# A change to a kernel

A Trainium2 kernel in raw Bass. Each change is traced through the code before it is run; then its result is given, and at the end why.

## The inputs

From the reference program:

~~~python
kernel_name = 'mk_sandwich_d1_jaxref_r4_f5bb2b'
~~~

The reference program's inputs, by name, type and shape:

~~~text
L0_attn_x: float32 [8, 512, 256]
L0_attn_Wqk_t: float32 [256, 256]
L0_attn_Wv_t: float32 [256, 256]
L0_attn_Wo_t: float32 [256, 256]
L0_attn_tau_t: float32 [16, 1, 1]
L0_attn_Wqk_c: float32 [256, 256]
L0_attn_Wv_c: float32 [256, 256]
L0_attn_Wo_c: float32 [256, 256]
L0_attn_tau_c: float32 [8, 1, 1]
L0_attn_ln1_w: float32 [256]
L0_attn_ln1_b: float32 [256]
L0_attn_ln2_w: float32 [256]
L0_attn_ln2_b: float32 [256]
L0_attn_gamma1: float32 [256]
L0_attn_gamma2: float32 [256]
L0_ffn_w_router: float32 [256, 8]
L0_ffn_w1: float32 [8, 256, 1024]
L0_ffn_b1: float32 [8, 1024]
L0_ffn_w2: float32 [8, 1024, 256]
L0_ffn_b2: float32 [8, 256]
~~~

## The kernel

This version passes the check below. Parts that the changes do not touch are left out, as marked.

~~~python
import math
import struct
from contextlib import ExitStack
import numpy as np
import concourse.bass as bass
from concourse import mybir
B, N, D = 8, 512, 256
H, DH = 16, 16
CH, CDH = 8, 32
NE, HID = 8, 1024
EPS = 1e-5
P = 128
C = N // P
KC = D // P
TOK = B * N
SUB = 256
HALVES = SUB // P
SUBTILES = (2 * TOK + NE * (SUB - 1)) // SUB
PAIRS = 2 * TOK // (2 * SUB)
SINGLES = SUBTILES - 2 * PAIRS
NUNITS = PAIRS + SINGLES
BLOCKS = HALVES * SUBTILES
STEPS_E = TOK // SUB
VE = 2 * NE
ROW = D + 4
W1ROW = (D + 1) * HID // P
W2ROW = HID * D // P + D
GROUPS = H // 4
SETS = 2 * GROUPS
UNITS = 4 * SETS
KA = 102
PRE_USES, POST_USES = 7, 22
BANK = POST_USES // 2
LOADS = 16 * 11
STORES = 16 * (H + 1)
CONST = {}
_at = 0
for _name, _width in [("ident", P), ("lower", P), ("ones", P), ("neg_half", P), ("indicator", 2 * H),
                      ("iota8", 4 * NE), ("region", 4 * NE), ("token", B * C), ("steps", NE * STEPS_E),
                      ("before", VE * VE), ("regions", VE), ("expert_steps", VE), ("unit", SUBTILES),
                      ("offset", SUBTILES), ("single", 3 * SINGLES), ("lane", 1), ("lanes", HALVES),
                      ("dump", BLOCKS)]:
    CONST[_name] = (_at, _width)
    _at += _width
NCONST = _at
VEC = {}
_at = 0
for _name, _width in [("gamma1", D), ("gamma2", D), ("tau_t", H), ("tau_c", 2), ("ln1_w", KC), ("ln1_b", KC),
                      ("ln2_w", KC), ("ln2_b", KC), ("router", KC * NE)]:
    VEC[_name] = (_at, _width)
    _at += _width
NVEC = _at
EARLY_AT = {9: ['norm1']}
PRE_AT = {0: ['xt0'], 1: ['xt1'], 2: ['qk0'], 3: ['qk1'], 7: ['sq'], 14: ['v0'], 15: ['v1']}
POST_AT = {2: ['residual'], 3: ['untok0'], 4: ['untok1', 'ontok'], 5: ['proj'], 7: ['x2t'], 8: ['qkc'], 9: ['gram', 'clear'], 10: ['dist'], 11: ['mix', 'weff'], 12: ['chan']}
LATE_AT = {1: ['z3t'], 2: ['logits'], 3: ['prefix']}
STEPS = [name for at in (EARLY_AT, PRE_AT, POST_AT, LATE_AT) for names in at.values() for name in names]
def schedule(eng, own):
    do = dict.fromkeys(STEPS + ["att", "att_end", "drain"], lambda *_: None)
    do.update(own)
    def body(b, par, att=True, early=False, pre=False, post=False, late=False, first=False):
        for pos in range(2 * SETS):
            if att:
                do["att"](b, par, pos, first)
            for flag, at, of, of_par in ((early, EARLY_AT, b + 2, par), (pre, PRE_AT, b + 1, 1 - par), (late, LATE_AT, b - 2, par),
                                         (post, POST_AT, b - 1, 1 - par)):
                for name in at.get(pos, []):
                    if flag:
                        do[name](of, of_par)
            if att:
                do["att_end"](b, par, pos, first)
    body(-2, 0, att=False, early=True)
    body(-1, 1, att=False, early=True, pre=True)
    body(0, 0, early=True, pre=True, first=True)
    body(1, 1, early=True, pre=True, post=True)
    with eng.Fori(0, B // 2 - 2) as lap:
        b = 2 * lap + 2
        body(b, 0, early=True, pre=True, post=True, late=True)
        body(b + 1, 1, early=True, pre=True, post=True, late=True)
    body(B - 2, 0, pre=True, post=True, late=True)
    body(B - 1, 1, post=True, late=True)
    do["drain"](B - 1, 1)
    body(B, 0, att=False, post=True, late=True)
    body(B + 1, 1, att=False, late=True)
def at_least(eng, sem, value):
    if not isinstance(value, int) or value > 0:
        eng.wait_ge(sem, value)
def wait_alone(eng, sem, value, spare):
    eng.wait_ge(sem, value)
    eng.sem_inc(spare, 1)
class Chain:
    def __init__(self, eng, sem, per):
        self.eng, self.sem, self.per, self.n, self.b = eng, sem, per, 0, 0
    def did(self, ins):
        ins.then_inc(self.sem, 1)
        self.n += 1
    def at(self, b):
        assert self.n in (0, self.per), (self.n, self.per)
        self.b, self.n = b, 0
    def wait(self, spare=None):
        self.eng.wait_ge(self.sem, self.b * self.per + self.n)
        if spare is not None:
            self.eng.sem_inc(spare, 1)
def program(nc, x, weights, vecs, consts, experts1, experts2, out):
    f32, bf16, i32, u32 = mybir.dt.float32, mybir.dt.bfloat16, mybir.dt.int32, mybir.dt.uint32
    ACT, ALU, AX = mybir.ActivationFunctionType, mybir.AluOpType, mybir.AxisListType
    ds = bass.ds
    IND = bass.IndirectOffsetOnAxis
    qs = nc.dram_tensor("q_parts", (KC, 3, DH, H // KC, N), bf16, kind="Internal").ap()
    ns = nc.dram_tensor("norm_parts", (3, H, N), bf16, kind="Internal").ap()
    rows = nc.dram_tensor("expert_rows", (NE * TOK, ROW), f32, kind="Internal").ap()
    ys = nc.dram_tensor("choice_rows", (2 * TOK + SUBTILES * SUB, D), f32, kind="Internal").ap()
    outer = ExitStack()
    with outer:
        def make(ctx):
            return (lambda n, s, d: ctx.enter_context(nc.sbuf_tensor(n, s, d)),
                    lambda n, s, d: ctx.enter_context(nc.psum_tensor(n, s, d)),
                    lambda n: ctx.enter_context(nc.semaphore(n)))
        sb, _, sem = make(outer)
        alone = sem("alone")
        X = sb("X", [P, B * C, D], f32)
        KT = sb("KT", [P, NCONST], f32)
        COUNT = sb("COUNT", [P, C + 1, NE], f32)
        RI = sb("RI", [P, SUBTILES, HALVES], i32)
        WI = sb("WI", [P, NUNITS], i32)
        OK = sb("OK", [P, SUBTILES, HALVES], f32)
        DUMP = sb("DUMP", [P, SUBTILES, HALVES], f32)
        FE = sb("FE", [P, SUBTILES], f32)
        def const(name):
            a, w = CONST[name]
            return KT[:, a:a + w]
        def rsqrt(v, chain, out_ap, var, y, t):
            chain.did(v.tensor_scalar(y.bitcast(i32), var.bitcast(i32), -0.5, 1597463007.0, ALU.mult, ALU.add))
            chain.wait()
            for n in range(3):
                chain.did(v.tensor_tensor(t, y, y, ALU.mult))
                chain.wait()
                chain.did(v.scalar_tensor_tensor(t, t, -0.5, var, ALU.mult, ALU.mult))
                chain.wait()
                chain.did(v.scalar_tensor_tensor(out_ap if n == 2 else y, t, 1.5, y, ALU.add, ALU.mult))
                chain.wait()
        def stats(v, chain, src, st, mv, var, signal):
            v.sem_inc(alone, 1)
            for c in range(C):
                chain.did(v.bn_stats(st[:, c, :], src(c)))
            chain.wait(alone)
            for c in range(C):
                chain.did(v.bn_aggr(mv[:, c, :], st[:, c, :]))
            chain.wait()
            v.tensor_scalar_add(var, mv[:, :, 1], EPS).then_inc(signal, 1)
        STATS = 2 * C
        mix = ExitStack()
        with mix:
            sb, pb, sem = make(mix)
            W = sb("W", [P, 6, KC, D], f32)
            wqk, wv, wo, wqkc, wvt, woc = range(6)
            VV = sb("VV", [P, NVEC], f32)
            MU = sb("MU", [P, B * C], f32)
            RS = sb("RS", [P, B * C], f32)
            ST = sb("ST", [P, C, 6], f32)
            MV = sb("MV", [P, C, 2], f32)
            SM = sb("SM", [P, 4, 2, C], f32)
            Z1 = sb("Z1", [P, C, D], f32)
            XT = sb("XT", [P, KC, N], f32)
            QF = sb("QF", [P, KC, N], f32)
            QR = sb("QR", [P, KC, N], f32)
            QP = sb("QP", [P, KC, 3, N], bf16)
            SQ = sb("SQ", [P, KC, N], f32)
            NF = sb("NF", [H, 2, N], f32)
            NP = sb("NP", [H, 3, N], bf16)
            OPA = sb("OPA", [KA, 2, 8 * N], bf16)
            OPB = sb("OPB", [KA, 2, 8 * N], bf16)
            VA = sb("VA", [P, 2, C, H, 32], f32)
            E = sb("E", [P, 2, 4, 2, N], f32)
            OT = sb("OT", [P, GROUPS, N], f32)
            ON = sb("ON", [P, C, D], f32)
            REC = sb("REC", [P, C, H], f32)
            OTN = sb("OTN", [P, KC, N], f32)
            ST2 = sb("ST2", [P, C, 6], f32)
            MV2 = sb("MV2", [P, C, 2], f32)
            SM2 = sb("SM2", [P, 6, C], f32)
            X1 = sb("X1", [P, C, D], f32)
            Z2, X2T, QC, Z3T = ON, OTN, ON, OTN
            GS = sb("GS", [P, 2, P], f32)
            DG = sb("DG", [P, 2, P], f32)
            L = sb("L", [P, 2, CDH], f32)
            LX = sb("LX", [P, 2, CDH], f32)
            LS = sb("LS", [P, 4, 2], f32)
            AT = sb("AT", [P, 2, P], f32)
            MB = sb("MB", [P, KC, D], f32)
            WE = sb("WE", [P, KC, D], f32)
            PAY = sb("PAY", [P, C, ROW], f32)
            ZERO = sb("ZERO", [P, C * ROW], f32)
            LG = sb("LG", [P, C, NE], f32)
            PR = sb("PR", [P, C, NE], f32)
            R4 = sb("R4", [P, 3, C], f32)
            TOP = sb("TOP", [P, C, NE], f32)
            TI = sb("TI", [P, C, NE], u32)
            TF = sb("TF", [P, C, NE], f32)
            OH = sb("OH", [P, 3, C, NE], f32)
            PX = sb("PX", [P, 2, C, NE], f32)
            RK = sb("RK", [P, 3, C, NE], f32)
            SF = sb("SF", [P, 2, C], f32)
            SLOT = sb("SLOT", [P, 2, C], i32)
            PS = pb("PS", [P, 2, 2, N], f32)
            PO = pb("PO", [P, N], f32)
            PA = pb("PA", [P, N], f32)
            PB = pb("PB", [P, 2, N], f32)
            def vec(name):
                a, w = VEC[name]
                return VV[:, a:a + w]
            x_loaded, v_loaded, w_loaded, x_rest = sem("x_loaded"), sem("v_loaded"), sem("w_loaded"), sem("x_rest")
            setup_done, setup_pool, early_links = sem("setup_done"), sem("setup_pool"), sem("early_links")
            pre_links, post_links = sem("pre_links"), sem("post_links")
            z1_ready, rs_ready = sem("z1_ready"), sem("rs_ready")
            qf_ready, sq_ready, qp_ready, np_ready = sem("qf_ready"), sem("sq_ready"), sem("qp_ready"), sem("np_ready")
            pre_full, pre_free = sem("pre_full"), sem("pre_free")
            post_full = sem("post_full")
            post_free = [sem("post_free0"), sem("post_free1")]
            q_written = sem("q_written")
            op_loaded = [sem("op_loaded0"), sem("op_loaded1")]
            s_full, e_ready, pv_done, po_read = sem("s_full"), sem("e_ready"), sem("pv_done"), sem("po_read")
            on_ready, otn_ready, z2_ready, x2t_ready = sem("on_ready"), sem("otn_ready"), sem("z2_ready"), sem("x2t_ready")
            qc_ready, dg_ready, l_ready, lx_ready, at_ready = (sem("qc_ready"), sem("dg_ready"), sem("l_ready"),
                                                              sem("lx_ready"), sem("at_ready"))
            mb_ready, we_ready, z3_ready, z3t_ready = sem("mb_ready"), sem("we_ready"), sem("z3_ready"), sem("z3t_ready")
            lg_ready, pr_ready, oh_ready, slot_ready = sem("lg_ready"), sem("pr_ready"), sem("oh_ready"), sem("slot_ready")
            table_links = sem("table_links")
            rows_clear, x1_ready, x1_links = sem("rows_clear"), sem("x1_ready"), sem("x1_links")
            half_ready = sem("half_ready")
            sent, rows_free = sem("sent"), sem("rows_free")
            HALF = sb("HALF", [P, 2, C], f32)
            WARM = sb("WARM", [P, C], f32)
            var1_ready, root1_ready = sem("var1_ready"), sem("root1_ready")
            var2_ready, root2_ready = sem("var2_ready"), sem("root2_ready")
            def emptied(eng, b, j):
                eng.wait_ge(post_free[j % 2], BANK * b + j // 2 + 2)
            def operand(tile, m):
                return tile[:, m, :].rearrange("p (h n) -> p h n", h=H // KC)
            def load_keys(eng, m):
                a, v = operand(OPA, m), qs[m].rearrange("k d h n -> (k d) h n")
                for at, parts in ((0, 3), (3, 2), (5, 1)):
                    eng.dma_start(a[DH * at:DH * (at + parts)], v[0:DH * parts]).then_inc(op_loaded[m], 16)
                eng.dma_start(a[6 * DH:6 * DH + 3], ns[:, 8 * m:8 * m + 8, :]).then_inc(op_loaded[m], 16)
            def load_queries(eng, m):
                o = operand(OPB, m)
                for at, part in ((5, 2), (4, 1), (3, 1), (2, 0), (1, 0), (0, 0)):
                    eng.dma_start(o[DH * at:DH * at + DH], qs[m][part]).then_inc(op_loaded[m], 16)
                eng.dma_start(o[6 * DH + 3:6 * DH + 6], ns[:, 8 * m:8 * m + 8, :]).then_inc(op_loaded[m], 16)
            def bank(b, j):
                if isinstance(b, int) and b == 0 and j in (1, 2):
                    return PB[:, j - 1, :]
                return PA[:, :]
            block = mix.enter_context(nc.Block())
            @block.sync
            def _(sp):
                xv = x.rearrange("(b p c) e -> b p c e", p=P, c=C)
                sp.dma_start(X[:, 0:C, :], xv[0]).then_inc(x_loaded, 16)
                sp.dma_start(VV[:, :], vecs).then_inc(v_loaded, 16)
                sp.dma_start(KT[:, :], consts).then_inc(v_loaded, 16)
                sp.dma_start(W[:, :, :, :], weights.rearrange("p (w k n) -> p w k n", w=6, k=KC)).then_inc(w_loaded, 16)
                for b in range(1, B):
                    sp.dma_start(X[:, C * b:C * b + C, :], xv[b]).then_inc(x_rest, 16)
                sp.wait_ge(setup_pool, 6)
                def store(b, m):
                    wait_alone(sp, qp_ready, KC * b + m + 1, alone)
                    at_least(sp, op_loaded[m], LOADS * b)
                    for h in range(H // KC):
                        sp.dma_start(qs[m][:, :, h, :].rearrange("x d n -> d x n"), QP[DH * h:DH * h + DH, m, :, :]
                                     ).then_inc(q_written, 16)
                def store_norms(b):
                    at_least(sp, np_ready, b + 1)
                    sp.dma_start(ns.rearrange("x h n -> h x n"), NP[:, :, :]).then_inc(q_written, 16)
                def load(b, m):
                    wait_alone(sp, q_written, STORES * (b + 1), alone)
                    at_least(sp, s_full, UNITS * b - UNITS // 2 * (1 - m))
                    load_keys(sp, m)
                    if not (isinstance(b, int) and b == 0):
                        load_queries(sp, m)
                def att(b, par, pos, first):
                    if pos == 0:
                        load(b, 1)
                do = {"att": att}
                def clear(b, par):
                    at_least(sp, rows_free, b + 1)
                    sp.dma_start(rows.rearrange("(e b p r) f -> b p e (r f)", e=NE, b=B, p=P)[ds(b, 1)]
                                 .rearrange("a p e f -> (a p) e f"),
                                 ZERO[:, :].unsqueeze(1).to_broadcast([P, NE, C * ROW])).then_inc(rows_clear, 16)
                do["clear"] = clear
                def sq(b, par):
                    store(b, 0)
                    store(b, 1)
                    store_norms(b)
                    load(b, 0)
                do["sq"] = sq
                schedule(sp, do)
            @block.gpsimd
            def _(pool):
                g = nc.gpsimd
                pool.sem_inc(rows_free, 1)
                two_ones = struct.unpack("<f", struct.pack("<I", 0x3F803F80))[0]
                g.memset(HALF[:, :, :], -0.5).then_inc(half_ready, 1)
                pool.wait_ge(half_ready, 1)
                g.memset(OPA[6 * DH:KA, :, :].bitcast(f32), two_ones).then_inc(setup_pool, 1)
                def rest_of_setup():
                    pool.wait_ge(z1_ready, 1)
                    pool.wait_ge(setup_pool, 1)
                    g.memset(OPB[6 * DH:KA, :, :].bitcast(f32), two_ones).then_inc(setup_pool, 1)
                    pool.wait_ge(setup_pool, 2)
                    g.memset(VA[:, :, :, :, :], 1.0).then_inc(setup_pool, 1)
                    g.memset(AT[:, :, :], 0.0).then_inc(setup_pool, 1)
                    g.memset(ZERO[:, :], 0.0).then_inc(setup_pool, 1)
                    g.memset(COUNT[:, :, :], 0.0).then_inc(setup_pool, 1)
                do = {}
                def qk(m):
                    def step(b, par):
                        pool.wait_ge(qf_ready, KC * b + m + 1)
                        g.tensor_tensor(SQ[:, m, :], QF[:, m, :], QF[:, m, :], ALU.mult).then_inc(sq_ready, 1)
                    return step
                do["qk0"], do["qk1"] = qk(0), qk(1)
                def residual(b, par):
                    at_least(pool, z3_ready, b)
                    mus, rss = SM2[:, 4, :], SM2[:, 5, :]
                    pool.wait_ge(rs_ready, b + 1)
                    g.tensor_copy(mus, MU[:, ds(C * b, C)]).then_inc(x1_links, 1)
                    g.tensor_copy(rss, RS[:, ds(C * b, C)]).then_inc(x1_links, 1)
                    pool.wait_ge(x1_links, 2 * b + 2)
                    g.tensor_tensor(X1[:, :, :], X[:, ds(C * b, C), :], mus.unsqueeze(2).to_broadcast([P, C, D]), ALU.subtract
                                    ).then_inc(x1_ready, 1)
                    pool.wait_ge(x1_ready, 2 * b + 1)
                    g.tensor_tensor(X1[:, :, :], X1[:, :, :], rss.unsqueeze(2).to_broadcast([P, C, D]), ALU.mult
                                    ).then_inc(x1_ready, 1)
                do["residual"] = residual
                def prefix(b, par):
                    pool.wait_ge(rows_clear, 16 * (b + 1))
                    wait_alone(pool, slot_ready, b + 1, alone)
                    for c in range(C):
                        for k in range(2):
                            g.indirect_dma_start(out=rows, out_offset=IND(ap=SLOT[:, k, c:c + 1], axis=0),
                                                 in_=PAY[:, c, :], in_offset=None).then_inc(sent, 16)
                    pool.wait_ge(sent, 16 * 2 * C * (b + 1))
                    pool.sem_inc(rows_free, 1)
                do["prefix"] = prefix
                def norm1(b, par):
                    if isinstance(b, int) and b == 0:
                        pool.wait_ge(setup_pool, 1)
                    pool.wait_ge(var1_ready, b + 1)
                    g.tensor_tensor(SM[:, 3, :, :], SM[:, 0, :, :], HALF[:, 0:2, :], ALU.pow).then_inc(root1_ready, 1)
                    if isinstance(b, int) and b == 0:
                        rest_of_setup()
                do["norm1"] = norm1
                def root(b, n):
                    pool.wait_ge(var2_ready, 3 * b + n + 1)
                    g.tensor_tensor(SM2[:, 3, :], SM2[:, 0, :], HALF[:, 0, :], ALU.pow).then_inc(root2_ready, 1)
                def proj(b, par):
                    root(b, 0)
                do["proj"] = proj
                def chan(b, par):
                    root(b, 1)
                    root(b, 2)
                do["chan"] = chan
                schedule(pool, do)
            @block.scalar
            def _(act):
                a = nc.scalar
                act.wait_ge(half_ready, 1)
                a.activation(WARM[:, :], HALF[:, 0, :], ACT.Exp)
                act.wait_ge(v_loaded, 32)
                do = {}
                def take(b, j):
                    act.wait_ge(pre_full, PRE_USES * b + j + 1)
                def takep(b, j):
                    act.wait_ge(post_full, POST_USES * b + j + 1)
                    return PB[:, j % 2, :]
                def affine(dst, src, w, bias):
                    return a.activation(dst, src, ACT.Identity, scale=w, bias=bias)
                def xt(k):
                    def step(b, par):
                        take(b, k)
                        affine(XT[:, k, :], bank(b, k), vec("ln1_w")[:, k:k + 1], vec("ln1_b")[:, k:k + 1]).then_inc(pre_free, 1)
                    return step
                do["xt0"], do["xt1"] = xt(0), xt(1)
                def qk(m):
                    def step(b, par):
                        take(b, 2 + m)
                        at_least(act, sq_ready, KC * b)
                        at_least(act, qp_ready, KC * b)
                        at_least(act, q_written, STORES * b)
                        a.copy(QF[:, m, :], bank(b, 2 + m)).then_inc(qf_ready, 1)
                        a.copy(QP[:, m, 0, :], bank(b, 2 + m)).then_inc(pre_free, 1)
                    return step
                do["qk0"], do["qk1"] = qk(0), qk(1)
                def vv(i):
                    def step(b, par):
                        take(b, 5 + i)
                        at_least(act, pv_done, SETS * (b - 1))
                        if isinstance(b, int) and b == 0:
                            act.wait_ge(setup_pool, 6)
                        a.copy(VA[:, par, 2 * i:2 * i + 2, :, 0:DH],
                               PA[:, :].rearrange("p (c h d) -> p c h d", c=2, h=H)).then_inc(pre_free, 1)
                    return step
                do["v0"], do["v1"] = vv(0), vv(1)
                def sq(b, par):
                    if isinstance(b, int) and b == 0:
                        act.wait_ge(q_written, STORES)
                        act.wait_ge(setup_pool, 6)
                        for m in range(KC):
                            load_queries(act, m)
                do["sq"] = sq
                def ontok(b, par):
                    for m in range(KC):
                        a.copy(OTN[:, m, :], takep(b, 4 + m)).then_inc(post_free[m], 1)
                do["ontok"] = ontok
                def x2t(b, par):
                    for k in range(KC):
                        affine(X2T[:, k, :], takep(b, 8 + k), vec("ln2_w")[:, k:k + 1], vec("ln2_b")[:, k:k + 1]
                               ).then_inc(post_free[k], 1)
                do["x2t"] = x2t
                def qkc(b, par):
                    for i in range(2):
                        a.copy(QC[:, 2 * i:2 * i + 2, :], takep(b, 10 + i).rearrange("p (c e) -> p c e", c=2)
                               ).then_inc(post_free[i], 1)
                do["qkc"] = qkc
                def mixc(b, par):
                    a.copy(MB[:, :, :], takep(b, 14).rearrange("p (k e) -> p k e", k=2)).then_inc(post_free[0], 1)
                do["mix"] = mixc
                def weff(b, par):
                    a.copy(WE[:, :, :], takep(b, 15).rearrange("p (k e) -> p k e", k=2)).then_inc(post_free[1], 1)
                do["weff"] = weff
                def z3t(b, par):
                    for k in range(KC):
                        a.copy(Z3T[:, k, :], takep(b, 18 + k)).then_inc(post_free[k], 1)
                do["z3t"] = z3t
                def att(b, par, pos, first):
                    s = pos // 2
                    if first and pos == 0:
                        act.wait_ge(setup_done, 1)
                    if pos % 2 == 0:
                        at_least(act, pv_done, SETS * b + s - 1)
                    for i in range(2):
                        h = 2 * (pos % 2) + i
                        u = 4 * s + h
                        act.wait_ge(s_full, UNITS * b + u + 1)
                        a.activation(E[:, s % 2, h, :, :], PS[:, u % 2, :, :], ACT.Exp,
                                     scale=vec("tau_t")[:, 4 * (s // 2) + h:4 * (s // 2) + h + 1]).then_inc(e_ready, 1)
                do["att"] = att
                def evacuate(b, g):
                    act.wait_ge(pv_done, SETS * b + 2 * g + 2)
                    if g == 0:
                        at_least(act, post_full, POST_USES * (b - 1) + C)
                    a.copy(OT[:, g, :], PO[:, :]).then_inc(po_read, 1)
                def att_end(b, par, pos, first):
                    if pos % 4 == 1:
                        if pos > 1:
                            evacuate(b, pos // 4 - 1)
                        elif not first:
                            evacuate(b - 1, GROUPS - 1)
                do["att_end"] = att_end
                do["drain"] = lambda b, par: evacuate(b, GROUPS - 1)
                def dist(b, par):
                    act.wait_ge(l_ready, b + 1)
                    for k in range(2):
                        a.activation(LX[:, k, :], L[:, k, :], ACT.Exp, bias=LS[:, 1, k:k + 1],
                                     accum_out=LS[:, 2, k:k + 1]).then_inc(lx_ready, 1)
                do["dist"] = dist
                def logits(b, par):
                    act.wait_ge(lg_ready, b + 1)
                    a.activation(PR[:, :, :], LG[:, :, :], ACT.Exp).then_inc(pr_ready, 1)
                do["logits"] = logits
                schedule(act, do)
            @block.vector
            def _(dve):
# ... lines 473 to 475 left out
                def scales():
                    dve.wait_ge(v_loaded, 32)
                    dve.wait_ge(w_loaded, 16)
                    v.tensor_scalar_mul(vec("tau_t"), vec("tau_t"), 2.0 / math.sqrt(DH))
                    v.tensor_scalar_mul(vec("tau_c"), vec("tau_c"), 2.0 / math.sqrt(N))
                    for k in range(KC):
                        v.tensor_tensor(W[:, wo, k, :], W[:, wo, k, :], vec("gamma1"), ALU.mult)
                        last = v.tensor_tensor(W[:, woc, k, :], W[:, woc, k, :], vec("gamma2"), ALU.mult)
                    last.then_inc(setup_done, 1)
                    dve.wait_ge(setup_done, 1)
                    dve.wait_ge(setup_pool, 6)
# ... lines 487 to 489 left out
                def take(b, j):
                    dve.wait_ge(pre_full, PRE_USES * b + j + 1)
                def takep(b, j):
                    dve.wait_ge(post_full, POST_USES * b + j + 1)
                    return PB[:, j % 2, :]
                def xs(b, c, n=1):
                    return X[:, ds(C * b + c, n), :]
# ... lines 497 to 525 left out
                def qk(m):
                    def step(b, par):
                        if m == 0:
                            pre.at(b)
                        dve.wait_ge(pre_free, PRE_USES * b + 3 + m)
                        pre.did(v.tensor_tensor(QR[:, m, :], QF[:, m, :], QP[:, m, 0, :], ALU.subtract))
                        pre.wait()
                        pre.did(v.tensor_copy(QP[:, m, 1, :], QR[:, m, :]))
                        pre.wait()
                        v.tensor_tensor(QP[:, m, 2, :], QR[:, m, :], QP[:, m, 1, :], ALU.subtract).then_inc(qp_ready, 1)
                    return step
                do["qk0"], do["qk1"] = qk(0), qk(1)
                def sq(b, par):
                    take(b, 4)
                    v.tensor_copy(NF[:, 0, :], PA[0:H, :]).then_inc(pre_free, 1)
                    dve.wait_ge(pre_free, PRE_USES * b + 5)
                    pre.did(v.tensor_copy(NP[:, 0, :], NF[:, 0, :]))
                    pre.wait()
                    pre.did(v.tensor_tensor(NF[:, 1, :], NF[:, 0, :], NP[:, 0, :], ALU.subtract))
                    pre.wait()
                    pre.did(v.tensor_copy(NP[:, 1, :], NF[:, 1, :]))
                    pre.wait()
                    v.tensor_tensor(NP[:, 2, :], NF[:, 1, :], NP[:, 1, :], ALU.subtract).then_inc(np_ready, 1)
                do["sq"] = sq
                def untok(half):
                    def step(b, par):
                        if half == 0:
                            post.at(b)
                        for c in (2 * half, 2 * half + 1):
                            ps = takep(b, c).rearrange("p (h e) -> p h e", e=32)
                            post.did(v.reciprocal(REC[:, c, :], ps[:, :, DH]))
                            post.wait()
                            v.tensor_tensor(ON[:, c, :].rearrange("p (h e) -> p h e", e=DH), ps[:, :, 0:DH],
                                            REC[:, c, :].unsqueeze(2).to_broadcast([P, H, DH]), ALU.mult).then_inc(post_free[c % 2], 1)
                    return step
                do["untok0"], do["untok1"] = untok(0), untok(1)
                def stats2(b, n, src):
                    var, r = SM2[:, 0, :], SM2[:, 3, :]
                    stats(v, post, src, ST2, MV2, var, var2_ready)
                    dve.wait_ge(root2_ready, 3 * b + n + 1)
                    return MV2, r
                def proj(b, par):
                    dve.wait_ge(x1_ready, 2 * (b + 1))
                    dve.sem_inc(alone, 1)
                    for i in range(2):
                        v.tensor_tensor(X1[:, 2 * i:2 * i + 2, :], takep(b, 6 + i).rearrange("p (c e) -> p c e", c=2),
                                        X1[:, 2 * i:2 * i + 2, :], ALU.add).then_inc(post_free[i], 1)
                    emptied(dve, b, 6)
                    emptied(dve, b, 7)
                    mv, r = stats2(b, 0, lambda c: X1[:, c, :])
                    for c in range(C):
                        i = v.tensor_scalar(Z2[:, c, :], X1[:, c, :], mv[:, c, 0:1], r[:, c:c + 1], ALU.subtract, ALU.mult)
                    i.then_inc(z2_ready, 1)
                do["proj"] = proj
                def gram(b, par):
                    v.tensor_copy(GS[:, :, :], takep(b, 12)[:, 0:2 * P].rearrange("p (k e) -> p k e", k=2)).then_inc(post_free[0], 1)
                    emptied(dve, b, 12)
                    v.tensor_tensor(DG[:, :, :], GS[:, :, :], const("ident").unsqueeze(1).to_broadcast([P, 2, P]),
                                    ALU.mult).then_inc(dg_ready, 1)
# ... lines 585 to 602 left out
                def mixc(b, par):
                    dve.wait_ge(lx_ready, 2 * b + 2)
                    post.did(v.reciprocal(LS[:, 3, :], LS[:, 2, :]))
                    post.wait()
                    for k in range(2):
                        post.did(v.tensor_scalar_mul(LX[:, k, :], LX[:, k, :], LS[:, 3, k:k + 1]))
                    post.wait()
                    for q in range(4):
                        r = slice(CDH * q, CDH * q + CDH)
                        i = v.tensor_copy(AT[r, :, r], LX[r, :, :])
                    i.then_inc(at_ready, 1)
# ... lines 614 to 632 left out
                def bc(ap):
                    return ap.unsqueeze(2).to_broadcast([P, C, NE])
# ... lines 635 to 694 left out
                def give(b, j):
                    if isinstance(b, int) and b == 0 and j < 4:
                        at_least(pe, pre_free, KC if j >= KC else 0)
                    else:
                        at_least(pe, pre_free, PRE_USES * b + j)
                    return bank(b, j)
                def givep(b, j):
                    pe.wait_ge(post_free[j % 2], BANK * b + j // 2 + 1)
                    return PB[:, j % 2, :]
# ... lines 704 to 733 left out
                def att_end(b, par, pos, first):
                    if pos > 1:
                        pv(b, par, pos // 2 - 1, pos % 2)
                    elif not first:
                        pv(b - 1, 1 - par, SETS - 1, pos % 2)
                do["att_end"] = att_end
                def drain(b, par):
                    pv(b, par, SETS - 1, 0)
                    pv(b, par, SETS - 1, 1)
                do["drain"] = drain
                def xt(k):
                    def step(b, par):
                        pe.wait_ge(z1_ready, b + 1)
                        ps = give(b, k)
                        for c in range(C):
                            i = t.transpose(ps[:, c * P:c * P + P], Z1[:, c, k * P:k * P + P], ident)
                        i.then_inc(pre_full, 1)
                    return step
                do["xt0"], do["xt1"] = xt(0), xt(1)
                def qk(m):
                    def step(b, par):
                        ps = give(b, 2 + m)
                        if isinstance(b, int) and b == 0:
                            pe.wait_ge(w_loaded, 16)
                        for k in range(KC):
                            i = t.matmul(ps[:, :], W[:, wqk, k, m * P:m * P + P], XT[:, k, :], start=(k == 0), stop=(k == KC - 1))
                        i.then_inc(pre_full, 1)
                    return step
                do["qk0"], do["qk1"] = qk(0), qk(1)
                def sq(b, par):
                    ps = give(b, 4)
                    for m in range(KC):
                        pe.wait_ge(sq_ready, KC * b + m + 1)
                        i = t.matmul(ps[0:H, :], const("indicator")[:, H * m:H * m + H], SQ[:, m, :], start=(m == 0), stop=(m == KC - 1))
                    i.then_inc(pre_full, 1)
                do["sq"] = sq
                def vv(i):
                    def step(b, par):
                        ps = give(b, 5 + i)
                        for c in range(2):
                            for k in range(KC):
                                cc = 2 * i + c
                                ins = t.matmul(ps[:, c * D:c * D + D], XT[:, k, cc * P:cc * P + P], W[:, wv, k, :],
                                               start=(k == 0), stop=(k == KC - 1))
                        ins.then_inc(pre_full, 1)
                    return step
                do["v0"], do["v1"] = vv(0), vv(1)
                def untok(half):
                    def step(b, par):
                        pe.wait_ge(po_read, GROUPS * (b + 1))
                        for c in (2 * half, 2 * half + 1):
                            ps = givep(b, c)
                            for g in range(GROUPS):
                                i = t.transpose(ps[:, g * P:g * P + P], OT[:, g, c * P:c * P + P], ident)
                            i.then_inc(post_full, 1)
                    return step
                do["untok0"], do["untok1"] = untok(0), untok(1)
                def ontok(b, par):
                    emptied(pe, b, 2)
                    emptied(pe, b, 3)
                    for m in range(KC):
                        ps = givep(b, 4 + m)
                        for c in range(C):
                            i = t.transpose(ps[:, c * P:c * P + P], ON[:, c, m * P:m * P + P], ident)
                        i.then_inc(post_full, 1)
                do["ontok"] = ontok
                def rows_times(b, j, lhs, rhs):
                    for i in range(2):
                        ps = givep(b, j + i)
                        for c in range(2):
                            for k in range(KC):
                                cc = 2 * i + c
                                ins = t.matmul(ps[:, c * D:c * D + D], lhs[:, k, cc * P:cc * P + P], rhs(k),
                                               start=(k == 0), stop=(k == KC - 1))
                        ins.then_inc(post_full, 1)
                def proj(b, par):
                    if isinstance(b, int) and b == 0:
                        pe.wait_ge(setup_done, 1)
                    emptied(pe, b, 4)
                    emptied(pe, b, 5)
                    rows_times(b, 6, OTN, lambda k: W[:, wo, k, :])
                do["proj"] = proj
                def x2t(b, par):
                    pe.wait_ge(z2_ready, b + 1)
                    for k in range(KC):
                        ps = givep(b, 8 + k)
                        for c in range(C):
                            i = t.transpose(ps[:, c * P:c * P + P], Z2[:, c, k * P:k * P + P], ident)
                        i.then_inc(post_full, 1)
                do["x2t"] = x2t
                def qkc(b, par):
                    emptied(pe, b, 8)
                    emptied(pe, b, 9)
                    rows_times(b, 10, X2T, lambda k: W[:, wqkc, k, :])
                do["qkc"] = qkc
                def gram(b, par):
                    emptied(pe, b, 10)
                    emptied(pe, b, 11)
                    ps = givep(b, 12)
                    for k in range(2):
                        for c in range(C):
                            i = t.matmul(ps[:, k * P:k * P + P], QC[:, c, k * P:k * P + P], QC[:, c, k * P:k * P + P],
                                         start=(c == 0), stop=(c == C - 1))
                    i.then_inc(post_full, 1)
                do["gram"] = gram
                def dist(b, par):
                    pe.wait_ge(dg_ready, b + 1)
                    ps = givep(b, 13)
                    for k in range(2):
                        t.matmul(ps[:, k * P:k * P + P], DG[:, k, :], const("neg_half"), start=True, stop=False)
                        i = t.matmul(ps[:, k * P:k * P + P], const("neg_half"), DG[:, k, :], start=False, stop=True)
                    i.then_inc(post_full, 1)
                do["dist"] = dist
                def mixc(b, par):
                    pe.wait_ge(at_ready, b + 1)
                    ps = givep(b, 14)
                    for k in range(2):
                        i = t.matmul(ps[:, k * D:k * D + D], AT[:, k, :], W[:, woc, k, :], start=True, stop=True)
                    i.then_inc(post_full, 1)
                do["mix"] = mixc
                def weff(b, par):
                    emptied(pe, b, 14)
                    ps = givep(b, 15)
                    for m in range(KC):
                        for k in range(KC):
                            i = t.matmul(ps[:, m * D:m * D + D], W[:, wvt, k, m * P:m * P + P], MB[:, k, :],
                                         start=(k == 0), stop=(k == KC - 1))
                    i.then_inc(post_full, 1)
                do["weff"] = weff
                def chan(b, par):
                    emptied(pe, b, 15)
                    rows_times(b, 16, X2T, lambda k: WE[:, k, :])
                do["chan"] = chan
                def z3t(b, par):
                    pe.wait_ge(z3_ready, b + 1)
                    for k in range(KC):
                        ps = givep(b, 18 + k)
                        for c in range(C):
                            i = t.transpose(ps[:, c * P:c * P + P], PAY[:, c, k * P:k * P + P], ident)
                        i.then_inc(post_full, 1)
                do["z3t"] = z3t
                def logits(b, par):
                    emptied(pe, b, 18)
                    emptied(pe, b, 19)
                    ps = givep(b, 20)
                    for c in range(C):
                        for k in range(KC):
                            i = t.matmul(ps[:, c * NE:c * NE + NE], Z3T[:, k, c * P:c * P + P], vec("router")[:, k * NE:k * NE + NE],
                                         start=(k == 0), stop=(k == KC - 1))
                    i.then_inc(post_full, 1)
                do["logits"] = logits
                def prefix(b, par):
                    pe.wait_ge(oh_ready, b + 1)
                    ps = givep(b, 21)
                    sel = OH[:, 2, :, :].rearrange("p c e -> p (c e)")
                    t.matmul(ps[:, 0:C * NE], const("lower"), sel, start=True, stop=True)
                    t.matmul(ps[:, C * NE:2 * C * NE], const("ones"), sel, start=True, stop=True).then_inc(post_full, 1)
# ... lines 891 to 894 left out
def blocks_of(t):
    return 2 * HALVES if t < PAIRS else HALVES
def first_block(t):
    return sum(blocks_of(u) for u in range(t))
def groups_of(t):
    return HID // P if t < PAIRS else HID // P // 2
def first_group(t):
    return sum(groups_of(u) for u in range(t))
def subtile_of(t):
    return first_block(t) // HALVES
def fill_tables(nc, dve, table_links, COUNT, const, free, tables):
    v, ALU, AX = nc.vector, mybir.AluOpType, mybir.AxisListType
    RI, WI, OK, DUMP, FE = tables
    S, at = SUBTILES, [0]
    def take(*shape):
        n = math.prod(shape)
        at[0] += n
        flat = free[:, at[0] - n:at[0]]
        if len(shape) == 1:
            return flat
        if len(shape) == 2:
            return flat.rearrange("p (a b) -> p a b", a=shape[0])
        return flat.rearrange("p (a b c) -> p a b c", a=shape[0], b=shape[1])
    linked = [0]
    def link(i):
        linked[0] += 1
        i.then_inc(table_links, 1)
        dve.wait_ge(table_links, linked[0])
# ... lines 923 to 980 left out
def stage2(nc, make, tables, const, alone, rows, ys, experts1, experts2):
    f32, f32r, i32 = mybir.dt.float32, mybir.dt.float32r, mybir.dt.int32
    ACT, ALU = mybir.ActivationFunctionType, mybir.AluOpType
    IND = bass.IndirectOffsetOnAxis
    RI, WI, OK, DUMP, FE = tables
    HC = HID // P
    PIECES = 4
    PIECE = KC * HID // PIECES
    PIECE_ORDER = (0, 2, 1, 3)
    BANKS = 4
    WIDE = 2 * SUB
    TB = 2 * HALVES
    assert KC * HID == HC * D
    ctx = ExitStack()
    with ctx:
        sb, pb, sem = make(ctx)
        XG = sb("XG", [P, 2, TB, ROW], f32)
# ... lines 998 to 1000 left out
        BW = sb("BW", [P, TB, D], f32)
        W1P = sb("W1P", [P, 2, KC * HID], f32r)
        W2P = sb("W2P", [P, 2, HC * D], f32r)
        XP = sb("XP", [P, 2, KC, WIDE], f32r)
        HP = sb("HP", [P, 2, HC * WIDE], f32r)
        Y = sb("Y", [P, 2, TB, D], f32)
        G = sb("G", [P, 2, TB], f32)
        NT = sb("NT", [P, 4, TB], f32)
        DI = sb("DI", [P, 2, TB], i32)
        PT = pb("PT", [P, KC, WIDE], f32)
        PH = pb("PH", [P, BANKS, WIDE], f32)
        PY = pb("PY", [P, TB, D], f32)
# ... lines 1013 to 1021 left out
        NOTES = 6
        block = ctx.enter_context(nc.Block())
        def turn_blocks(t):
            return sum(blocks_of(u) for u in range(t % 2, t + 1, 2))
        def piece(tile, q):
            return tile[:, q * PIECE:(q + 1) * PIECE]
        def region(part, j):
            return HP[:, part, j * WIDE:(j + 1) * WIDE]
        def chunks_per_group(t):
            return HC // groups_of(t)
        def width(t):
            return blocks_of(t) * P
        def chunk_free(t, c):
            return first_group(t) + c // chunks_per_group(t) + 1
        @block.sync
        def _(sp):
            for t in range(NUNITS):
                row = nc.sync.value_load(WI[0:1, t:t + 1], min_val=0, max_val=(NE - 1) * P)
                if t >= 2:
                    sp.wait_ge(b1_ready, t - 1)
                    sp.wait_ge(w1_lo, PIECES * (t - 1))
                sp.dma_start(WG1[:, t % 2, :], experts1[bass.ds(row, P), :]).then_inc(w1_loaded[t % 2], 16)
                if t >= 2:
                    sp.wait_ge(b2_ready, t - 1)
                    sp.wait_ge(w2_lo, PIECES * (t - 1))
                sp.dma_start(WG2[:, t % 2, :], experts2[bass.ds(row, P), :]).then_inc(w2_loaded[t % 2], 16)
        @block.gpsimd
        def _(pool):
            g = nc.gpsimd
            def gather_rows(t):
                if t >= 2:
                    pool.wait_ge(xt_full, t - 1)
                    pool.wait_ge(g_ready, t - 1)
                for i in range(blocks_of(t)):
                    b = first_block(t) + i
                    g.indirect_dma_start(out=XG[:, t % 2, i, :], out_offset=None, in_=rows,
                                         in_offset=IND(ap=RI[:, b // HALVES, b % HALVES:b % HALVES + 1], axis=0)
                                         ).then_inc(x_gathered[t % 2], 16)
            def send(t):
                pool.wait_ge(y_ready, first_block(t + 1))
                for i in range(blocks_of(t)):
                    g.indirect_dma_start(out=ys, out_offset=IND(ap=DI[:, t % 2, i:i + 1], axis=0),
                                         in_=Y[:, t % 2, i, :], in_offset=None).then_inc(y_sent[t % 2], 16)
            def weigh_bias(t):
                n = blocks_of(t)
                pool.wait_ge(g_ready, t + 1)
                pool.wait_ge(w2_loaded[t % 2], 16 * (t // 2 + 1))
                g.tensor_tensor(BW[:, 0:n, :], WG2[:, t % 2, HC * D:].unsqueeze(1).to_broadcast([P, n, D]),
                                G[:, t % 2, 0:n].unsqueeze(2).to_broadcast([P, n, D]), ALU.mult).then_inc(b2_ready, 1)
# ... lines 1071 to 1121 left out
            def result(t, i):
                if i == 0:
                    dve.wait_ge(y_region, first_group(t + 1))
                    dve.wait_ge(b2_ready, t + 1)
                    if t >= 2:
                        dve.wait_ge(y_sent[t % 2], 16 * turn_blocks(t - 2))
                v.scalar_tensor_tensor(Y[:, t % 2, i, :], PY[:, i, :], G[:, t % 2, i:i + 1], BW[:, i, :], ALU.mult, ALU.add
                                       ).then_inc(y_ready, 1)
# ... lines 1130 to 1161 left out
            def hidden(t):
                for j in range(groups_of(t)):
                    u = first_group(t) + j
                    dve.wait_ge(h_hi, u + 1)
                    v.tensor_tensor(region(1, j), PH[:, u % BANKS, :], region(0, j).bitcast(f32), ALU.subtract
                                    ).then_inc(h_lo, 1)
                    if t >= 1 and j < blocks_of(t - 1):
                        result(t - 1, j)
# ... lines 1170 to 1199 left out
            def turn(t):
                pe.wait_ge(x_gathered[t % 2], 16 * turn_blocks(t))
                if t >= 1:
                    pe.wait_ge(x_lo, t)
                for k in range(KC):
                    for i in range(blocks_of(t)):
                        last = m.transpose(PT[:, k, i * P:i * P + P], XG[:, t % 2, i, k * P:k * P + P], const("ident"))
                last.then_inc(xt_full, 1)
# ... lines 1208 to 1231 left out
def stage3(nc, make, X, rsqrt, ys, out):
    f32 = mybir.dt.float32
    ACT, ALU = mybir.ActivationFunctionType, mybir.AluOpType
    STEPS3 = B // 2
    CC = 2 * C
    ctx = ExitStack()
    with ctx:
        sb, pb, sem = make(ctx)
        YC = sb("YC", [P, 2, 2, 2, C * D], f32)
        S = sb("S", [P, 2, CC, D], f32)
        T = sb("T", [P, 2, CC, D], f32)
        O = sb("O", [P, 2, CC, D], f32)
        ST = sb("STF", [P, CC, 6], f32)
        MV = sb("MVF", [P, CC, 2], f32)
        SM = sb("SMF", [P, 3, CC], f32)
        R = sb("RF3", [P, 2, 2, CC], f32)
# ... lines 1248 to 1254 left out
        @block.sync
        def _(sp):
            for i in range(STEPS3):
                at_least(sp, summed, 2 * (i - 1))
                for h in range(2):
                    sp.dma_start(YC[:, i % 2, h, :, :], yv[2 * i + h]).then_inc(loaded[i % 2][h], 16)
        @block.gpsimd
        def _(pool):
            for i in range(STEPS3):
                at_least(pool, normed, CC * (i - 1))
                for h in range(2):
                    pool.wait_ge(loaded[i % 2][h], 16 * (i // 2 + 1))
                    y = YC[:, i % 2, h, :, :].rearrange("p k (c e) -> p k c e", c=C)
                    nc.gpsimd.tensor_tensor(S[:, i % 2, C * h:C * h + C, :], y[:, 0], y[:, 1], ALU.add).then_inc(summed, 1)
# ... lines 1269 to 1273 left out
            def add(i):
                at_least(dve, stored[i % 2], 32 * (i // 2))
                for h in range(2):
                    dve.wait_ge(normed, CC * i + C * h + C)
                    b = 2 * i + h
                    v.tensor_tensor(O[:, i % 2, C * h:C * h + C, :], T[:, i % 2, C * h:C * h + C, :],
                                    X[:, C * b:C * b + C, :], ALU.add).then_inc(added, 1)
# ... lines 1281 to 1302 left out
            def store(i):
                for h in range(2):
                    act.wait_ge(added, 2 * i + h + 1)
                    act.dma_start(ov[2 * i + h], O[:, i % 2, C * h:C * h + C, :].rearrange("p c e -> p (c e)")
                                  ).then_inc(stored[i % 2], 16)
# ... lines 1308 to 1318 left out
def constants():
    a = np.zeros((P, NCONST), np.float32)
    def put(name, value):
        at, w = CONST[name]
        a[:, at:at + w] = np.broadcast_to(value, (P, w))
# ... lines 1324 to 1327 left out
    put("neg_half", np.where(p // CDH == q // CDH, -0.5, 0))
    put("indicator", np.concatenate([np.where(8 * m + p // DH == np.arange(H), -0.5, 0) for m in range(KC)], 1))
    put("iota8", np.tile(np.arange(NE), C))
    put("region", np.tile(np.arange(NE) * TOK, C))
    put("token", (np.arange(B)[None, :, None] * N + p[:, :, None] * C + np.arange(C)).reshape(P, -1))
    put("steps", np.tile(np.arange(STEPS_E) * SUB, NE))
# ... lines 1334 to 1344 left out
def kernel(**inputs):
# ... lines 1346 to 1348 left out
    def cols(v, n):
        return v.reshape(n, P).T
    def square(w):
        return w.reshape(KC, P, D).transpose(1, 0, 2).reshape(P, KC * D)
    def by_partition(w):
        return w.reshape(NE, -1, P, w.shape[-1]).transpose(0, 2, 1, 3).reshape(NE * P, -1)
# ... lines 1355 to 1373 left out
    aps = [nc.dram_tensor(k, v.shape, mybir.dt.from_np(v.dtype), kind="ExternalInput").ap() for k, v in arrays.items()]
    out = nc.dram_tensor("out", (TOK, D), mybir.dt.float32, kind="ExternalOutput").ap()
# ... lines 1376 to 1379 left out
~~~

## The check

Each version is built for the chip and then run in the instruction-level simulator with its race detector on. The run must end, and the outputs must be finite and agree with the reference within bounds. A version can fail by a data race, a semaphore race, a deadlock, NaN or inf, wrong values, a read of memory that it has not written, or a refusal by the build. The simulator fills memory that was never written with NaN and refuses most reads of bytes that still belong to an earlier tile.

## Change 1, to the kernel above

~~~diff
--- before.py
+++ after.py
@@ -32,7 +32,7 @@
 PRE_USES, POST_USES = 7, 22
 BANK = POST_USES // 2
 LOADS = 16 * 11
-STORES = 16 * (H + 1)
+STORES = 16 * (3 * KC + 1)
 CONST = {}
 _at = 0
 for _name, _width in [("ident", P), ("lower", P), ("ones", P), ("neg_half", P), ("indicator", 2 * H),
@@ -265,9 +265,8 @@
                 def store(b, m):
                     wait_alone(sp, qp_ready, KC * b + m + 1, alone)
                     at_least(sp, op_loaded[m], LOADS * b)
-                    for h in range(H // KC):
-                        sp.dma_start(qs[m][:, :, h, :].rearrange("x d n -> d x n"), QP[DH * h:DH * h + DH, m, :, :]
-                                     ).then_inc(q_written, 16)
+                    for k in range(3):
+                        sp.dma_start(qs[m][k].rearrange("d h n -> h d n"), QP[:, m, k, :]).then_inc(q_written, 16)
                 def store_norms(b):
                     at_least(sp, np_ready, b + 1)
                     sp.dma_start(ns.rearrange("x h n -> h x n"), NP[:, :, :]).then_inc(q_written, 16)
~~~

### Trace

1. Hunks.
 - Hunk 1 sets `STORES` from 16*(H+1) = 272 to 16*(3*KC+1) = 112. It is the unit of every printed wait on `q_written`.
 - Hunk 2 replaces, in `store(b, m)`, eight DMAs per half (one per head, all three parts) with three (one per part, all eight heads). Source is `QP[:, m, k, :]`, destination `qs[m][k].rearrange("d h n -> h d n")`, semaphore `q_written`.

2. Does the constant match the issues? `sq` runs `store(b, 0)`, `store(b, 1)`, `store_norms(b)`, that is 3 + 3 + 1 = 7 DMAs, each `then_inc(q_written, 16)`. 7*16 = 112 = `STORES`. After b=0 the total is 112, after b=3 it is 448, after b=7 it is 896. `load(b, ...)` waits for `STORES * (b + 1)`: 112, 448, 896. The counts agree exactly, so neither a hang nor an early pass comes from them.

3. Could a printed wait still use the old number? ScalarE's `qk` waits `at_least(act, q_written, STORES * b)` and its `sq` at b=0 waits `act.wait_ge(q_written, STORES)`. Both use the name. The loop value b = 2*lap+2 multiplies by 112 instead of 272. No literal 272 is printed.

4. Does every element reach the same DRAM place? `qs` is (KC, 3, DH, 8, N) = (2, 3, 16, 8, 512). In elements, d steps 4096, h steps 512 and n steps 1. Before, partition 16h+d, part x went to `qs[m][x, d, h, :]`. Now the destination walks h (8), d (16), n (512), and the source walks p = 0..127, n. Row number 16h+d on the destination meets p = 16h+d on the source.
 - First row: p=0 goes to h=0, d=0, offset 0.
 - p=17 goes to h=1, d=1, offset 512+4096 = 4608.
 - p=127 goes to h=7, d=15, offset 3584+61440 = 65024, and its 512 elements end at 65536 = 16*8*512.
 All in bounds, each named once. Values are the same as before.

5. Are the operands legal? The source is bf16 [128, 512] and the destination bf16 [8, 16, 512]; both hold 65536 elements, with no cast. The SBUF side takes partitions from dim 0 alone, which is what the DMA page of the Trainium skill requires, here one row per step; h and d are split only on the DRAM side. The last dimension is contiguous on both sides, 1 KiB per row.

6. The two shapes have different ranks. Does the builder accept that? The other printed plain DMAs match dimension by dimension where both sides can be seen, for example `NP[:, :, :]` (16, 3, 512) with "h x n", and `clear` reshapes to three dimensions. That is a style, not a rule. The Trainium skill describes DMAs whose two sides have different slowest dimensions and picks k dividing both; it does not say what the builder checks. This remains the open risk.

7. How does the new DMA spread? Slowest dimensions are 8 and 128, so k = 8. On the HWDGE queue the sequencer posts the other 16-8 = 8 at once, so partial values of `q_written` prove nothing. The waits demand the full total of all seven DMAs (112 at b=0), which needs every engine increment. No intermediate value is waited for. 128 rows over 8 engines is 16 rows each, far below 65,535 descriptors.

8. Is the source complete before the read? One DMA now reads all 128 partitions of part k. `wait_alone(sp, qp_ready, KC * b + m + 1, alone)` stands before the loop. VectorE increments `qp_ready` on the part 2 write, after `pre.wait()` covers the part 1 copy. Part 0 is ScalarE's copy with `pre_free`, which VectorE waits for at `PRE_USES * b + 3 + m`. All three parts are ordered.

9. Can QP be overwritten during a store? ScalarE's block b waits `q_written >= 112*b`: b=1 needs 112, b=2 needs 224, b=7 needs 784, every store through b-1. VectorE's writes to parts 1 and 2 follow ScalarE's `pre_free`. Closed.

10. Can qs be overwritten while it is still being loaded? `at_least(sp, op_loaded[m], LOADS * b)` stands before the stores: 176 at b=1, which is 4 key and 7 query loads. `load_keys` and `load_queries` address `qs` unchanged, and all rows exist once 112*(b+1) has arrived. Could the next block's increments stand in for a missing one? `store(b+1)` comes after SP's own `load(b, 0)` and `load(b, 1)` waits, so no.

11. Weighing. Counts, element mapping, write-after-read and read-after-write orders close. The riskiest new access is the [128, 512] to [8, 16, 512] store; its values close by row number 16h+d, and `STORES * (b + 1)` closes its order. Only a builder check on equal shapes could stop it, and nothing printed shows one. The forecast is a pass, with a build refusal as the alternative.

Verdict before the run: it passes the check (chance of passing: 72 in 100).

### Result

The version passed the check.

## Why change 1 passed

A near version deadlocked:

~~~text
DeadlockException: Deadlock detected!
simulate(): machine quiescent with 52 timeline(s) still parked — deadlock:
  core 0 I-1910: parked on SemWait { wait: SyncWait { sync_type: semaphore, id: 117, ant_name: Some("pre_free"), wait_mode: sem_ge_imm, wait_value: Some(10), wait_reg: None }, receive_overhead_ns: 7 }
  core 0 I-3706: parked on SemWait { wait: SyncWait { sync_type: semaphore, id: 117, ant_name: Some("pre_free"), wait_mode: sem_ge_imm, wait_value: Some(6), wait_reg: None }, receive_overhead_ns: 29 }
[cut]
~~~

From that version to this one:

~~~diff
--- before.py
+++ after.py
@@ -33,5 +33,5 @@
 BANK = POST_USES // 2
 LOADS = 16 * 11
-STORES = 16 * (H + 1)
+STORES = 16 * (3 * KC + 1)
 CONST = {}
 _at = 0
~~~

The place most easily broken is the agreement between the number of stores and `STORES`. `sq` issues three DMAs for each of two halves plus one in `store_norms`: 7 * 16 = 112 per block, and `STORES = 16 * (3 * KC + 1)` is 112. So `wait_alone(sp, q_written, STORES * (b + 1), alone)` and ScalarE's `act.wait_ge(q_written, STORES)` can be met, and only by all the stores issued so far.

The near version has the same three DMAs but keeps `STORES = 16 * (H + 1)`, 272. At b=0 only 112 can ever arrive. ScalarE stops in its `sq`, before `v0`, so `pre_free` stays at 5: four ScalarE increments and VectorE's one. The wait for 6 is likely TensorE's `give(b, 5 + i)` for `v1` at b=0. The wait for 10 is likely VectorE's `qk0` at b=1, 7 + 3. The printed part of the message shows these two followers, not the `q_written` wait.

The deciding rule, that a wait needs increments which are really issued, comes from the code. The values are kept because row 16h+d on the DRAM side meets partition 16h+d of `QP`.

The trace in hindsight. The forecast was right. Step 2 decided it: seven DMAs, 112 per block, equal to `STORES`. Step 3 added that the printed ScalarE waits use the name too, and the one in ScalarE's `sq`, like SP's own wait in `load(0, 0)`, is one that the near version could not meet. The recount agrees: 448 after b=3, 896 after b=7, last row offset 65024, `LOADS` 176 from 4 + 7 loads, 784 needed at b=7. The doubt of step 6 is settled for the build and the simulator: a [128, 512] source into an [8, 16, 512] destination is accepted. How it spreads on a chip, k = 8 in step 7, is not run. No step rested on left-out lines; step 6 left the builder's rule open rather than guessing it.

To carry over. When several DMAs are merged into fewer that raise the same semaphore, recount the issues per block, times 16, against the constant in every wait on it, on all engines. Then match source rows to destination rows by their flat number.
